# Extra TensorE warm-up matmuls between cross-attention and the expert loop, paced by the last group's scatter semaphore

A Trainium2 kernel in raw Bass, reviewed for correctness before it was run.

## The reference

~~~python
import numpy as np
import jax
import jax.numpy as jnp
def _softmax(x, axis=-1):
    return jax.nn.softmax(x, axis=axis)
def _gelu(x):
    return jax.nn.gelu(x, approximate=True)
def _silu(x):
    return jax.nn.silu(x)
def _sigmoid(x):
    return jax.nn.sigmoid(x)
def _layernorm(x, axis=-1, eps=1e-05):
    m = jnp.mean(x, axis=axis, keepdims=True)
    v = jnp.var(x, axis=axis, keepdims=True)
    return (x - m) / jnp.sqrt(v + eps)
def _scatter_add(tgt, idx, src, axis=0):
    return tgt.at[idx].add(src)
def _segment_sum(src, seg, n):
    return jax.ops.segment_sum(src, seg, n)
kernel_name = 'mk_decoder_preln_d1_seqx_r8_92bb44'
def setup_inputs(seed: int=0):
    np.random.seed(seed)
    _w = jnp.asarray
    def _rec_inputs():
        import jax
        import jax.numpy as jnp
        _rk = jax.random.key(seed)
        x = -0.0003929 + 0.9999 * jax.random.normal(jax.random.fold_in(_rk, 1), (8, 256, 256), jnp.float32)
        _lenS = 256 - jax.random.randint(jax.random.fold_in(_rk, 7), (8,), 0, max(1, 256 // 4) + 1, jnp.int32)
        _lenS2 = 64 - jax.random.randint(jax.random.fold_in(_rk, 8), (8,), 0, max(1, 64 // 4) + 1, jnp.int32)
        _ctx_1024P = jax.random.normal(jax.random.fold_in(_rk, 11), (8, 16, 128), jnp.float32)
        _ctx_1024c = jax.random.dirichlet(jax.random.fold_in(_rk, 511), 0.3 * jnp.ones((16,), jnp.float32), (8, 64))
        _ctx_1024t = jnp.einsum('bsk,bkd->bsd', _ctx_1024c, _ctx_1024P)
        _ctx_1024t = _ctx_1024t * jax.lax.rsqrt(jnp.mean(jnp.square(_ctx_1024t)) + 1e-12) * 0.953939
        ctx_1024 = -0.000494167 + 1.00018 * (_ctx_1024t + 0.3 * jax.random.normal(jax.random.fold_in(_rk, 611), (8, 64, 128), jnp.float32))
        _validS = jnp.arange(256)[None, :] < _lenS[:, None]
        _validS2 = jnp.arange(64)[None, :] < _lenS2[:, None]
        _causal = jnp.tril(jnp.ones((256, 256), dtype=bool))
        mask_BxS2_bf1 = jnp.ones((8, 64), dtype=bool)
        return (x, ctx_1024, mask_BxS2_bf1)
    x, ctx_1024, mask_BxS2_bf1 = _rec_inputs()
    def _L0_attn_setup():
        import jax, jax.numpy as jnp
        import numpy as np
        B, S, HID = (1, 512, 256)
        NH, NKV, D = (16, 4, 128)
        QPG = NH // NKV
        GROUP = (QPG + 2) * D
        TOTAL = NKV * GROUP
        key = jax.random.key(seed)
        k0, k1, k2 = jax.random.split(key, 3)
        x = jax.random.normal(k0, (B, S, HID), dtype=jnp.float32)
        weight_qkv = jax.random.normal(k1, (TOTAL, HID), dtype=jnp.float32) * 0.02
        weight_proj = jax.random.normal(k2, (HID, NH * D), dtype=jnp.float32) * 0.02
        return {'x': x, 'weight_qkv': weight_qkv, 'weight_proj': weight_proj}
    _L0_attn_all = _L0_attn_setup()
    _L0_attn_in = {k: v for k, v in _L0_attn_all.items() if k in ('weight_qkv', 'weight_proj')}
    del _L0_attn_all
    def _L0_xattn_setup():
        import jax, jax.numpy as jnp
        import numpy as np
        N_HEADS = 16
        N_KV_HEADS = 8
        HEAD_DIM = 128
        D_TEXT = 256
        D_VISION = 128
        GROUPS = N_HEADS // N_KV_HEADS
        key = jax.random.key(seed)
        ks = jax.random.split(key, 6)
        B, T_text, T_vis = (4, 256, 72)
        text_hidden = jax.random.normal(ks[0], (B, T_text, D_TEXT), dtype=jnp.float32)
        vision_tokens = jax.random.normal(ks[1], (B, T_vis, D_VISION), dtype=jnp.float32)
        vision_mask = jnp.ones((B, T_vis), dtype=bool)
        s = 0.02
        Wq = jax.random.normal(ks[2], (D_TEXT, N_HEADS * HEAD_DIM), dtype=jnp.float32) * s
        Wk = jax.random.normal(ks[3], (D_VISION, N_KV_HEADS * HEAD_DIM), dtype=jnp.float32) * s
        Wv = jax.random.normal(ks[4], (D_VISION, N_KV_HEADS * HEAD_DIM), dtype=jnp.float32) * s
        Wo = jax.random.normal(ks[5], (N_HEADS * HEAD_DIM, D_TEXT), dtype=jnp.float32) * s
        return {'text_hidden': text_hidden, 'vision_tokens': vision_tokens, 'vision_mask': vision_mask, 'Wq': Wq, 'Wk': Wk, 'Wv': Wv, 'Wo': Wo}
    _L0_xattn_all = _L0_xattn_setup()
    _L0_xattn_in = {k: v for k, v in _L0_xattn_all.items() if k in ('Wq', 'Wk', 'Wv', 'Wo')}
    del _L0_xattn_all
    def _L0_ffn_setup():
        import jax, jax.numpy as jnp
        import numpy as np
        NUM_EXPERTS = 8
        TOP_K = 2
        EMB = 256
        MLP = 512
        B, S = (4, 128)
        key = jax.random.key(seed)
        ks = jax.random.split(key, 5)
        scale_x = 1.0
        return {'x': jax.random.normal(ks[0], (B, S, EMB), dtype=jnp.float32), 'gate_kernel': jax.random.normal(ks[1], (EMB, NUM_EXPERTS), dtype=jnp.float32) / np.sqrt(EMB), 'w0_kernel': jax.random.normal(ks[2], (NUM_EXPERTS, EMB, MLP), dtype=jnp.float32) / np.sqrt(EMB), 'w1_kernel': jax.random.normal(ks[3], (NUM_EXPERTS, EMB, MLP), dtype=jnp.float32) / np.sqrt(EMB), 'wo_kernel': jax.random.normal(ks[4], (NUM_EXPERTS, MLP, EMB), dtype=jnp.float32) / np.sqrt(MLP)}
    _L0_ffn_all = _L0_ffn_setup()
    _L0_ffn_in = {k: v for k, v in _L0_ffn_all.items() if k in ('gate_kernel', 'w0_kernel', 'w1_kernel', 'wo_kernel')}
    del _L0_ffn_all
    return {'x': x, 'ctx_1024': ctx_1024, 'mask_BxS2_bf1': mask_BxS2_bf1, 'L0_attn_weight_qkv': _L0_attn_in['weight_qkv'], 'L0_attn_weight_proj': _L0_attn_in['weight_proj'], 'L0_xattn_Wq': _L0_xattn_in['Wq'], 'L0_xattn_Wk': _L0_xattn_in['Wk'], 'L0_xattn_Wv': _L0_xattn_in['Wv'], 'L0_xattn_Wo': _L0_xattn_in['Wo'], 'L0_ffn_gate_kernel': _L0_ffn_in['gate_kernel'], 'L0_ffn_w0_kernel': _L0_ffn_in['w0_kernel'], 'L0_ffn_w1_kernel': _L0_ffn_in['w1_kernel'], 'L0_ffn_wo_kernel': _L0_ffn_in['wo_kernel']}
def reference(x, ctx_1024, mask_BxS2_bf1, L0_attn_weight_qkv, L0_attn_weight_proj, L0_xattn_Wq, L0_xattn_Wk, L0_xattn_Wv, L0_xattn_Wo, L0_ffn_gate_kernel, L0_ffn_w0_kernel, L0_ffn_w1_kernel, L0_ffn_wo_kernel):
    import jax
    import jax.numpy as jnp
    def _L0_attn_ref(x, weight_qkv, weight_proj):
        import jax, jax.numpy as jnp
        import numpy as np
        B, S, HID = (1, 512, 256)
        NH, NKV, D = (16, 4, 128)
        QPG = NH // NKV
        GROUP = (QPG + 2) * D
        TOTAL = NKV * GROUP
        b, s, _ = x.shape
        qkv = jnp.einsum('bsh,ph->bsp', x, weight_qkv).reshape(b, s, NKV, GROUP)
        q = qkv[..., :QPG * D].reshape(b, s, NKV, QPG, D)
        k = qkv[..., QPG * D:(QPG + 1) * D]
        v = qkv[..., (QPG + 1) * D:]
        scale = 1.0 / jnp.sqrt(jnp.float32(D))
        scores = jnp.einsum('bsgqd,btgd->bgqst', q, k) * scale
        causal = jnp.tril(jnp.ones((s, s), dtype=bool))
        scores = jnp.where(causal, scores, jnp.finfo(scores.dtype).min)
        attn = jax.nn.softmax(scores, axis=-1)
        out = jnp.einsum('bgqst,btgd->bsgqd', attn, v)
        out = out.reshape(b, s, NH * D)
        return jnp.einsum('bse,he->bsh', out, weight_proj)
    def _L0_xattn_ref(text_hidden, vision_tokens, vision_mask, Wq, Wk, Wv, Wo):
        import jax, jax.numpy as jnp
        import numpy as np
        N_HEADS = 16
        N_KV_HEADS = 8
        HEAD_DIM = 128
        D_TEXT = 256
        D_VISION = 128
        GROUPS = N_HEADS // N_KV_HEADS
        B, T_text, _ = text_hidden.shape
        T_vis = vision_tokens.shape[1]
        scale = jnp.float32(np.sqrt(HEAD_DIM))
        q = (text_hidden @ Wq).reshape(B, T_text, N_HEADS, HEAD_DIM).transpose(0, 2, 1, 3)
        k = (vision_tokens @ Wk).reshape(B, T_vis, N_KV_HEADS, HEAD_DIM).transpose(0, 2, 1, 3)
        v = (vision_tokens @ Wv).reshape(B, T_vis, N_KV_HEADS, HEAD_DIM).transpose(0, 2, 1, 3)
        k = jnp.repeat(k, GROUPS, axis=1)
        v = jnp.repeat(v, GROUPS, axis=1)
        scores = jnp.einsum('bhtd,bhsd->bhts', q, k) / scale
        mask = vision_mask[:, None, None, :]
        scores = jnp.where(mask, scores, -jnp.inf)
        attn = jax.nn.softmax(scores, axis=-1)
        attn = jnp.nan_to_num(attn, nan=0.0)
        out = jnp.einsum('bhts,bhsd->bhtd', attn, v)
        out = out.transpose(0, 2, 1, 3).reshape(B, T_text, N_HEADS * HEAD_DIM)
        return out @ Wo
    def _L0_ffn_ref(x, gate_kernel, w0_kernel, w1_kernel, wo_kernel):
        import jax, jax.numpy as jnp
        import numpy as np
        NUM_EXPERTS = 8
        TOP_K = 2
        EMB = 256
        MLP = 512
        B, S = (4, 128)
        gate_logits = jnp.einsum('bsd,de->bse', x, gate_kernel)
        top_k_weights, top_k_indices = jax.lax.top_k(gate_logits, TOP_K)
        top_k_weights = jax.nn.softmax(top_k_weights.astype(jnp.float32), axis=-1).astype(x.dtype)
        one_hot = jax.nn.one_hot(top_k_indices, NUM_EXPERTS, dtype=x.dtype)
        combine = jnp.einsum('bsk,bske->bse', top_k_weights, one_hot)
        h0 = jnp.einsum('bsd,edm->bsem', x, w0_kernel)
        h1 = jnp.einsum('bsd,edm->bsem', x, w1_kernel)
        inter = jax.nn.silu(h0) * h1
        out = jnp.einsum('bse,bsem,emd->bsd', combine, inter, wo_kernel)
        return out
    x = x + _L0_attn_ref(_layernorm(x, axis=-1), L0_attn_weight_qkv, L0_attn_weight_proj)
    x = x + _L0_xattn_ref(_layernorm(x, axis=-1), ctx_1024, mask_BxS2_bf1, L0_xattn_Wq, L0_xattn_Wk, L0_xattn_Wv, L0_xattn_Wo)
    x = x + _L0_ffn_ref(_layernorm(x, axis=-1), L0_ffn_gate_kernel, L0_ffn_w0_kernel, L0_ffn_w1_kernel, L0_ffn_wo_kernel)
    return x
_drawn_inputs = setup_inputs
def setup_inputs(seed=0):
    import zlib
    import numpy as np
    out = dict(_drawn_inputs(seed))
    spreads = {}
    factors = {'L0_xattn_Wq': 4.371, 'L0_xattn_Wk': 3.76}
    for name, (base, spread) in spreads.items():
        noise = np.random.default_rng([zlib.crc32(name.encode()), seed]).standard_normal(out[name].shape)
        drawn = base * np.exp(spread * noise) if base else spread * noise
        out[name] = jnp.asarray(drawn.astype(out[name].dtype))
    for name, factor in factors.items():
        out[name] = (out[name] * factor).astype(out[name].dtype)
    return out
~~~

## The kernel before

This version passed the check below.

Parts that the change does not touch are left out, as marked.

~~~python
import math
from contextlib import ExitStack
import concourse.bass as bass
from concourse import mybir
F32 = mybir.dt.float32
F32R = mybir.dt.float32r
BF16 = mybir.dt.bfloat16
I32 = mybir.dt.int32
U8 = mybir.dt.uint8
ALU = mybir.AluOpType
ACT = mybir.ActivationFunctionType
AX_X = mybir.AxisListType.X
P = 128
EPS = 1e-5
NEG = -1e30
BIG = 3e38
BASE = 16512
class Split:
    def __init__(self, hi, lo):
        self.hi, self.lo = hi, lo
    def __getitem__(self, at):
        return Split(self.hi[at], self.lo[at])
    def view(self, pattern, **sizes):
        return Split(self.hi.rearrange(pattern, **sizes), self.lo.rearrange(pattern, **sizes))
def keep_busy(pe, out, square, times):
    for _ in range(times):
        pe.matmul(out, square, square, start=True, stop=True, skip_group_check=True)
# ... lines 28 to 44 left out
def self_attention(nc, cm, w_qkv, w_proj):
    S, HID, NT, D, HC = cm.S, cm.HID, cm.NT, P, cm.HC
    NH = w_proj.shape[1]
    NKV = (w_qkv.shape[2] // D - NH) // 2
    QPG = NH // NKV
    PAIRS, TP, TT = cm.PAIRS, cm.TP, cm.TT
    SCALE = float(D) ** -0.5
    UNITS = 2 * NH
    GROUPS = UNITS // QPG
    ALL = PAIRS * UNITS
    CW = P + 2 * P
    AFTER = 9
    LAG = 3
    x_all, ident, bank = cm.x_all, cm.ident, cm.bank
    hole, wide, high_end = cm.Room(cm, "a", cm.Z_AT, cm.KEEP_AT), cm.Room(cm, "a", cm.W_AT + 16384, cm.WO_AT), \
        cm.Room(cm, "a", cm.WO_AT + 4096, cm.END)
    def sem(name):
        return cm.sems.enter_context(nc.semaphore("a_" + name))
    nobody = hole.tile("nobody", [P, cm.ROW])
    causal = hole.tile("causal", [P, CW])
    prob = hole.tile("prob", [P, 3, CW])
    negmax = hole.tile("negmax", [P, 4, 2])
    rowsum = hole.tile("rowsum", [P, 4, 2])
    rinv = hole.tile("rinv", [P, 4, 2])
    ln_stats = hole.tile("ln_stats", [P, TT, 6])
    ln_mv = hole.tile("ln_mv", [P, TT, 2])
    ln_var = hole.tile("ln_var", [P, TT])
    ln_rstd = hole.tile("ln_rstd", [P, TT])
    minus_half = hole.tile("minus_half", [P, TT])
# ... lines 74 to 76 left out
    q_first = wide.tile("q_first", [P, QPG, 2, P])
    k_first = wide.tile("k_first", [P, NKV, 2, P])
# ... lines 79 to 81 left out
    stage = cm.Room(cm, "a", high_end.at, cm.END).tile("stage", [P, 6, 1024])
# ... lines 83 to 85 left out
    masked = high_end.tile("masked", [P, 2, CW])
    K_AT, V_AT, Q_AT = 0, NKV * D, 2 * NKV * D
# ... lines 88 to 90 left out
    PIECES = ["k", "q0", "v", "q1", "p0", "q2", "p1", "q3", "p2", "p3"]
# ... lines 92 to 149 left out
    STEPS = ALL + AFTER
# ... lines 151 to 201 left out
    def attention_gpsimd(pool):
        pool.memset(ident[:], 0.0).then_inc(ident_made, 1)
        pool.memset(causal[:], 0.0).then_inc(mask_made, 1)
        pool.wait_ge(ident_made, 1)
        pool.affine_select(out=ident[:], in_=ident[:], compare_op=ALU.not_equal, fill=1.0, base=0,
                           pattern=[[-1, P]], channel_multiplier=1).then_inc(ident_made, 1)
        pool.memset(minus_half[:], -0.5).then_inc(half_made, 1)
# ... lines 209 to 366 left out
    def attention_tensor(pe, tail):
# ... lines 368 to 379 left out
        def fill(name):
# ... lines 381 to 383 left out
            if what == "xt":
                for t in range(TT):
                    ins = pe.transpose(bank[n][:, t * P:(t + 1) * P], xn[:, t, name[2] * P:(name[2] + 1) * P],
                                       ident[:])
            elif what == "v":
                t = name[2]
# ... lines 390 to 408 left out
        def transposes(u):
            pe.wait_ge(prob_ready, 2 * (u + 1))
            wait_free(("t", u))
            for j in range(3):
                ins = pe.transpose(bank["t"][:, j * P:(j + 1) * P], prob[:, u % 3, j * P:(j + 1) * P], ident[:])
            ins.then_inc(full["t"], 1)
        def values(G):
# ... lines 416 to 442 left out
        pe.wait_ge(ident_made, 2)
        keep_busy(pe, bank["s0"][:, 0:P], ident[:], 20)
        pe.wait_ge(xn_ready, TT)
        fill(first[0][0])
# ... lines 447 to 525 left out
def cross_and_experts(nc, cm, mask, Wq, Wk, Wv, Wo, gate, w0, w1, we):
    HID, NT, HC, PAIRS, TP, TT, S = cm.HID, cm.NT, cm.HC, cm.PAIRS, cm.TP, cm.TT, cm.S
    D = P
    S2 = mask.shape[1]
    NH = Wq.shape[1]
    NG = Wk.shape[1] // D
    KP = 2 * S2
    SCALE = float(D) ** -0.5
    HALF = NH // 2 * S2
    NJ = NH * S2 // P
    NM = NH // 4 * HC
    x_all, ident, bank, slots, out = cm.x_all, cm.ident, cm.bank, cm.slots, cm.out
    WqT, wk, ctxT, keep_u8 = cm.WqT, cm.wk, cm.ctxT, cm.keep_u8
    E, MLP = w0.shape[0], w0.shape[2]
    MC = MLP // P
    ROW = cm.ROW
    ID, WEIGHT = HID, HID + 1
    TOKENS = NT * P
    REGION = TOKENS
    EMPTY = E * REGION
    TILES = 2 * NT + E - 1
    LAST = TILES - 1
    NEVER = -3e38
    PEEL, UNROLL, ROWBUFS = E - 1, 4, 4
    GROUPS = [(p * TT, TT) for p in range(PAIRS - 1)] + [(NT - TT, TT // 2), (NT - TT // 2, TT // 2)]
    GL = len(GROUPS) - 1
    group_of = {first + i: g for g, (first, n) in enumerate(GROUPS) for i in range(n)}
    def sem(name):
        return cm.sems.enter_context(nc.semaphore("b_" + name))
# ... lines 555 to 557 left out
    wo = w_room.tile("wo", [P, NH, HID])
    VW_even = w_room.split("VW0", [P, NG, 2, HID])
    M = w_room.split("M", [P, HC, 2, NH, S2])
    VW = [VW_even, w_room.split("VW1", [P, NG, 2, HID])]
    wo_room = room(cm.WO_AT + 4096, cm.PT_HI_AT)
    kT = wo_room.tile("kT", [P, NG, KP])
    early = room(wo_room.at, wo_room.at + NG * KP * 4)
    keep = early.tile("keep", [P, PAIRS * KP])
    share = early.tile("share", [P, P])
    vT = wo_room.tile("vT", [P, NG, KP])
    wv = wo_room.tile("wv", [P, NG * D])
    xnT = wo_room.split("xnT", [P, HC, TP])
    pT_lo = wo_room.tile("pT_lo", [P, 2, NJ, P], F32R)
    pT = Split(room(cm.PT_HI_AT, cm.XN_AT).tile("pT_hi", [P, 2, NJ, P], F32R), pT_lo)
    xn = room(cm.XN_AT, cm.PROB_AT).tile("xn", [P, TT, HID])
    prob = room(cm.PROB_AT, cm.END).tile("prob", [P, 2, NH * S2])
    small = room(cm.SMALL_AT, cm.W_AT)
    bias_at = small.at
    bias = small.tile("bias", [P, PAIRS * KP], F32R)
    share_r = small.tile("share_r", [P, P], F32R)
    rowmax = small.tile("rowmax", [P, 2, NH])
    rowsum = small.tile("rowsum", [P, 2, NH])
    rinv = small.tile("rinv", [P, 2, NH])
    ln_stats = small.tile("ln_stats", [P, TT, 6])
    ln_mv = small.tile("ln_mv", [P, TT, 2])
    ln_var = small.tile("ln_var", [P, TT])
    ln_rstd = small.tile("ln_rstd", [P, TT])
    minus_half = small.tile("minus_half", [P, TT])
    g_stats = small.tile("g_stats", [P, TT, 6])
    g_mv = small.tile("g_mv", [P, TT, 2])
    g_var = small.tile("g_var", [P, TT])
    g_rstd = small.tile("g_rstd", [P, TT])
    g_shift = small.tile("g_shift", [P, TT])
    gate_w = small.tile("gate", [P, HC, E])
    experts = small.tile("experts", [P, TT, E])
    onehot = small.tile("onehot", [P, 2, TT, E])
    taken = small.tile("taken", [P, NT, E], BF16)
    sofar = small.tile("sofar", [P, E], BF16)
    sums = small.tile("sums", [P, E])
    earlier = small.tile("earlier", [P, P], BF16)
    ones = small.tile("ones", [P, P], BF16)
    top = small.tile("top", [P, 2, TT])
    chosen = small.tile("chosen", [P, TT])
    gap = small.tile("gap", [P, TT])
    gap_plus = small.tile("gap_plus", [P, TT])
    second = small.tile("second", [P, TT])
    pos = small.tile("pos", [P, 2, TT])
    pos_i = small.tile("pos_i", [P, len(GROUPS), 2, TT], I32)
    small = room(max(cm.KEEP_AT, small.at), cm.W_AT)
    logits = small.tile("logits", [P, TT, E])
    work = small.tile("work", [P, TT, E])
    pair_bytes = TT * HID * 4
    packed_bytes = TT * ROW * 4
    zone_z = room(cm.Z_AT, cm.SMALL_AT).tile("packed_z", [P, TT, ROW])
    zone_x = room(0, packed_bytes).tile("packed_x", [P, TT, ROW])
    zone_y = room(packed_bytes, 2 * packed_bytes).tile("packed_y", [P, TT, ROW])
    zone_n = room(cm.XN_AT, cm.END).tile("packed_n", [P, TT, ROW])
# ... lines 615 to 617 left out
    rowsT = [room(at, cm.END).tile("rowsT%d" % g, [P, HC, n * P])
             for g, (at, (_, n)) in enumerate(zip(rowsT_at, GROUPS))]
    late = room(cm.CTX_AT, cm.Z_AT)
    steps_of = late.tile("steps_of", [P, E, NT])
    numbers = late.tile("numbers", [P, TILES])
    before = late.tile("before", [P, E, E])
    tiles_cmp = late.tile("tiles_cmp", [P, E, NT])
    tile_sums = late.tile("tile_sums", [P, E, E])
    tiles = late.tile("tiles", [P, E])
    start_of = late.tile("start_of", [P, E])
    end_of = late.tile("end_of", [P, E])
    base = late.tile("base", [P, E])
    table = room(cm.X_AT + 2 * pair_bytes, cm.X_AT + 3 * pair_bytes)
    begun = table.tile("begun", [P, TILES, E])
    passed = table.tile("passed", [P, TILES, E])
    place = table.tile("place", [P, TILES, E])
    late = room(bias_at, bias_at + 2048)
    expert_of = late.tile("expert_of", [P, TILES], I32)
    row_of = late.tile("row_of", [P, TILES], I32)
    expert_f = late.tile("expert_f", [P, TILES])
    row_f = late.tile("row_f", [P, TILES])
    W_all = room(cm.W_AT, cm.WO_AT).tile("W", [P, 2 * E, 2, HC * MLP], F32R)
    W = Split(W_all[:, :, 0, :], W_all[:, :, 1, :])
    We = room(cm.WO_AT, cm.PT_HI_AT).tile("We", [P, E, MC, HID])
    rows = room(cm.Z_AT, cm.SMALL_AT).tile("rows", [P, ROWBUFS, ROW])
    loop = room(cm.PT_HI_AT, cm.XN_AT)
    xT = loop.split("xT", [P, 2, HC, P])
    y = loop.tile("y", [P, 2, HID])
    interT = room(cm.PROB_AT + 4096, cm.END).tile("interT", [P, 2, MC, P])
    loop = room(cm.X_AT, cm.IDENT_AT)
    sil = loop.tile("sil", [P, 2, MLP])
    inter = loop.tile("inter", [P, 2, MLP])
# ... lines 650 to 666 left out
    sofar_ready = sem("sofar_ready")
    scattered = [sem("scattered%d" % g) for g in range(len(GROUPS))]
    late_consts, table_ready = sem("late_consts"), sem("table_ready")
    w_loaded = [sem("w_loaded%d" % e) for e in range(E)]
# ... lines 671 to 676 left out
    row_added = sem("row_added")
    H0_BANKS, H1_BANKS, XT_BANK, IT_BANK, Y_BANK = ("q", "t"), ("s0", "s1"), "o0", "o1", "y0"
    MASK_AT = cm.last_step - 6
    tail = {cm.last_step - 1: [("k", 0, 0)], cm.last_step: [("k", 0, 1)]}
# ... lines 681 to 731 left out
    SLOTS = [(p, t) for p in range(PAIRS) for t in range(TT)] + [(PAIRS, 0), (PAIRS, 1)]
    ROT = {0: ("s0", "s1", "y1"), 1: ("q", "t", "y1")}
# ... lines 734 to 736 left out
    READER = {"k": "act", "v": "act", "rt": "act", "gate": "act", "rank": "dve", "count": "dve"}
# ... lines 738 to 800 left out
    with nc.Block() as block:
        @block.sync
        def _(sp):
# ... lines 804 to 836 left out
            for g, (_, n) in enumerate(GROUPS):
                sp.wait_ge(scattered[g], 16 * 2 * n)
            def load_rows(q, j):
                wait_added(sp, q, j, 1 - ROWBUFS)
# ... lines 841 to 850 left out
        def _(pool):
# ... lines 852 to 872 left out
            def ids(g):
# ... lines 874 to 878 left out
                if g == 2:
                    pool.wait_ge(scattered[0], 16 * 2 * TT)
                    pool.wait_ge(full[order.bank(("gate", 1, 0))], order.full(("gate", 1, 0)))
                if g == GL - 1:
                    pool.wait_ge(scattered[1], 16 * 2 * TT)
                if g == GL:
                    for last in (("t", PAIRS - 1, TT - 2, 1), ("gate", GL - 1, 0)):
# ... lines 886 to 891 left out
            def scatter(g, k, of=None):
# ... lines 893 to 903 left out
                for t in of or range(n):
                    pool.indirect_dma_start(slots[:, :], bass.IndirectOffsetOnAxis(pos_i[:, g, k, t:t + 1], 0),
                                            rows_of[:, t, :], None).then_inc(scattered[g], 16)
            power(0)
            pool.memset(ones[:], 1.0).then_inc(consts, 1)
# ... lines 909 to 963 left out
        def _(act):
# ... lines 965 to 979 left out
            def pack(g):
# ... lines 981 to 983 left out
                if g == 2:
                    act.wait_ge(scattered[0], 16 * 2 * TT)
                if g == 3:
                    act.wait_ge(scattered[1], 16 * 2 * TT)
                act.wait_ge(g_shift_ready, g + 1)
                for rows_of, done in zip(packed[g], (rows_packed, rows_again)):
# ... lines 990 to 1065 left out
            def copy_it(q, j):
                act.wait_ge(it_full, count(q, j, 1))
                act.activation(interT[:, j % 2, :, :].rearrange("p c n -> p (c n)"), bank[IT_BANK][:], ACT.Copy)\
                    .then_inc(it_copied, 1)
            def copy_hi(q, j):
# ... lines 1071 to 1076 left out
        def _(dve):
# ... lines 1078 to 1224 left out
            def weigh_again(g):
                dve.wait_ge(scattered[g], 16 * TT)
                dve.tensor_copy(packed[g][0][:, :, WEIGHT], second[:]).then_inc(second_weight, 1)
            def tile_table():
# ... lines 1229 to 1342 left out
            def copy_lo(q, j):
                dve.wait_ge(xt_hi, count(q, j, 1))
                dve.tensor_tensor(xT.lo[:, j % 2, :, :].rearrange("p c n -> p (c n)"), bank[XT_BANK][:, 0:HC * P],
                                  xT.hi[:, j % 2, :, :].rearrange("p c n -> p (c n)").bitcast(F32),
                                  ALU.subtract).then_inc(xt_lo, 1)
            def copy_y(q, j):
                dve.wait_ge(y_full, count(q, j, 1))
                wait_added(dve, q, j, -1)
                dve.tensor_scalar(y[:, j % 2, :], bank[Y_BANK][:, 0:HID], rows[:, j % ROWBUFS, WEIGHT:WEIGHT + 1],
                                  None, ALU.mult).then_inc(y_copied, 1)
            def run(q, j):
                if j == 0 and q is None:
                    copy_lo(None, 0)
                if q is not None or j < LAST:
                    copy_lo(q, j + 1)
                dve.wait_ge(h1_full, count(q, j, 1))
                dve.wait_ge(silu_done, count(q, j, 1))
                dve.tensor_tensor(inter[:, j % 2, :], bank[H1_BANKS[j % 2]][:], sil[:, j % 2, :], ALU.mult)\
                    .then_inc(inter_done, 1)
                if q is not None or j > 0:
                    copy_y(q, j - 1)
                if q is None and 2 * j + 6 < 2 * E:
                    split_lo(2 * j + 6, 2 * j + 7)
            all_tiles(dve, run)
            copy_y(None, LAST)
        @block.tensor
        def _(pe):
            def wait_free(name):
                prior = order.before(name)
                if prior is None:
                    cm.bank_done(pe, order.bank(name))
                elif prior[0] == "s":
                    pe.wait_ge(shifted, 2 * (prior[1] * TT + prior[2]) + prior[3] + 1)
                elif prior[0] == "y":
                    pe.wait_ge(y_added, prior[1] * TT + prior[2] + 1)
                else:
                    pe.wait_ge(free[order.bank(prior)], order.free(prior))
            def copied(name):
                pe.wait_ge(free[order.bank(name)], order.free(name))
            def fill(name):
                what, p, i = name
                n = order.bank(name)
                wait_free(name)
                if what == "xt":
                    if i == 0:
                        pe.wait_ge(xn_ready, (p + 1) * TT)
                    for t in range(TT):
                        ins = pe.transpose(bank[n][:, t * P:(t + 1) * P], xn[:, t, i * P:(i + 1) * P], ident[:])
                elif what in ("k", "v"):
                    if what == "v" and p == 0 and i == 0:
                        pe.wait_ge(wv_loaded, 16)
                    w = {"k": wk, "v": wv}[what]
                    for j in range(4):
                        g = 4 * i + j
                        ins = pe.matmul(bank[n][:, j * P:(j + 1) * P], w[:, g * D:(g + 1) * D],
                                        ctxT[:, p * KP:(p + 1) * KP], start=True, stop=True, skip_group_check=True)
                elif what == "m":
                    if i == 0:
                        copied(("k", p, 0))
                        copied(("k", p, 1))
                    for j in range(4):
                        h, c = 4 * (i // HC) + j, i % HC
                        ins = pe.matmul(bank[n][:, j * P:(j + 1) * P], WqT[:, h, c * P:(c + 1) * P],
                                        kT[:, h // 2, :], start=True, stop=True, skip_group_check=True)
                elif what == "vw":
                    if i == 0:
                        copied(("v", p, 0))
                        copied(("v", p, 1))
                        if p == 0:
                            pe.wait_ge(wo_loaded, 16)
                    for b in range(2):
                        for h in range(2):
                            ins = pe.matmul(bank[n][h * S2:(h + 1) * S2, b * HID:(b + 1) * HID],
                                            vT[:, i, b * S2:(b + 1) * S2], wo[:, 2 * i + h, :],
                                            start=True, stop=True, skip_group_check=True)
                elif what == "rt":
                    ins = transpose_rows(p, i, bank[n])
                elif what == "gate":
                    ins = gate_logits(p, bank[n])
                elif what == "rank":
                    ins = ranks(p, bank[n])
                else:
                    ins = counts(bank[n])
                ins.then_inc(full[n], 1)
            def transpose_rows(g, i, b):
                first, n = GROUPS[g]
                pe.wait_ge(rows_packed, first + n)
                for c in ((i,) if n == TT else range(HC)):
                    for t in range(n):
                        at = (c * n + t) * P if n < TT else t * P
                        ins = pe.transpose(b[:, at:at + P], packed[g][0][:, t, c * P:(c + 1) * P], ident[:])
                return ins
            def gate_logits(g, b):
                n = GROUPS[g][1]
                for c in range(HC if n == TT else 1):
                    copied(("rt", g, c))
                if g == 0:
                    pe.wait_ge(gate_loaded, 16)
                for t in range(n):
                    for c in range(HC):
                        ins = pe.matmul(b[:, t * E:(t + 1) * E], rowsT[g][:, c, t * P:(t + 1) * P], gate_w[:, c, :],
                                        start=c == 0, stop=c == HC - 1, skip_group_check=True)
                return ins
            def ranks(g, b):
                first, n = GROUPS[g]
                pe.wait_ge(taken_ready, g + 1)
                here = taken[:, first:first + n, :].rearrange("p t e -> p (t e)")
                if g == 0:
                    pe.wait_ge(consts, E + 4)
                pe.matmul(b[:, 0:n * E], earlier[:], here, start=True, stop=False, skip_group_check=True)
                if g > 0:
                    pe.wait_ge(sofar_ready, g)
                    pe.matmul(b[:, 0:n * E].rearrange("p (t e) -> p t e", e=E), ones[:],
                              sofar[:].unsqueeze(1).to_broadcast([P, n, E]), start=False, stop=False,
                              skip_group_check=True)
                for s in range(1, n):
                    ins = pe.matmul(b[:, s * E:n * E], ones[:], here[:, 0:(n - s) * E], start=False, stop=s == n - 1,
                                    skip_group_check=True)
                return ins
            def counts(b):
                first, n = GROUPS[GL]
                pe.matmul(b[:, 0:E], ones[:], sofar[:], start=True, stop=False, skip_group_check=True)
                for t in range(first, first + n):
                    ins = pe.matmul(b[:, 0:E], ones[:], taken[:, t, :], start=False, stop=t == first + n - 1,
                                    skip_group_check=True)
                return ins
            def scores(p, t):
                if (p, t) == (0, 0):
                    pe.wait_ge(mask_ready, 2)
                    pe.wait_ge(share_ready, 1)
                if t == 0:
                    for c in range(HC):
                        copied(("xt", p, c))
                    for i in range(NM):
                        copied(("m", p, i))
                b = t // 2
                for j in range(2):
                    n = order.bank(("s", p, t, j))
                    wait_free(("s", p, t, j))
                    for c in range(HC):
                        mm3(pe, bank[n][:], xnT[:, c, t * P:(t + 1) * P],
                            M[:, c, b, 8 * j:8 * j + 8, :].view("p h s -> p (h s)"), c == 0, False)
                    at = p * KP + b * S2
                    masked = bias[:, at:at + S2].unsqueeze(1).to_broadcast([P, NH // 2, S2])
                    pe.matmul(bank[n][:].rearrange("p (h s) -> p h s", s=S2), share_r[:], masked,
                              start=False, stop=True, skip_group_check=True).then_inc(full[n], 1)
            def transposes(p, t):
                pe.wait_ge(prob_ready, p * TT + t + 1)
                for j in range(2):
                    n = order.bank(("t", p, t, j))
                    wait_free(("t", p, t, j))
                    for i in range(4):
                        at = (4 * j + i) * P
                        ins = pe.transpose(bank[n][:, i * P:(i + 1) * P], prob[:, t % 2, at:at + P], ident[:])
                    ins.then_inc(full[n], 1)
            def outputs(p, t):
                b = t // 2
                n = order.bank(("y", p, t))
                wait_free(("y", p, t))
                for j in range(2):
                    copied(("t", p, t, j))
                if t == 0:
                    for g in range(NG):
                        copied(("vw", p, g))
                for j in range(NJ):
                    ins = mm3(pe, bank[n][:, 0:HID], pT[:, t % 2, j, :], VW[p % 2][:, j, b, :], j == 0, j == NJ - 1)
                ins.then_inc(full[n], 1)
            def tail_fills(s):
                for name in tail.get(s, []):
                    if name == ("k", 0, 0):
                        pe.wait_ge(ctx_masked, 1)
                    fill(name)
            cm.attention_tensor(pe, tail_fills)
            for name in start:
                fill(name)
            for p, t in SLOTS:
                if p < PAIRS:
                    scores(p, t)
                if fills_first(p, t):
                    for name in early_fills(p, t):
                        fill(name)
                if earlier_tile(p, t, 2):
                    outputs(*earlier_tile(p, t, 2))
                if fills_first(p, t):
                    for name in late_fills(p, t):
                        fill(name)
                    if earlier_tile(p, t, 1):
                        transposes(*earlier_tile(p, t, 1))
                else:
                    for name in fills_at(p, t, 0):
                        fill(name)
                    if t < 3 and earlier_tile(p, t, 1):
                        transposes(*earlier_tile(p, t, 1))
                    if (p, t) == (PAIRS, 1):
                        keep_busy(pe, bank[IT_BANK][:, 0:P], ident[:], 16)
                    for name in fills_at(p, t, 1):
                        fill(name)
                    if t == 3:
                        transposes(*earlier_tile(p, t, 1))
            keep_busy(pe, bank[IT_BANK][:, 0:P], ident[:], 36)
            def xt(q, j):
                n = j // ROWBUFS + 1
                pe.wait_ge(rows_loaded[j % ROWBUFS], 16 * n if q is None else q * 16 + 16 * n)
                wait(pe, xt_lo, q, j, 0)
                for c in range(HC):
                    ins = pe.transpose(bank[XT_BANK][:, c * P:(c + 1) * P], rows[:, j % ROWBUFS, c * P:(c + 1) * P],
                                       ident[:])
                ins.then_inc(xt_full, 1)
            def expert(q, j):
                return pe.value_load(expert_of[0:1, bass.ds(count(q, j), 1)], min_val=0, max_val=E - 1)
            def hidden(q, j, e, half_of, banks, done):
                for c in range(HC):
                    w = Split(*[a[:, bass.ds(e * 2 + half_of, 1), c * MLP:(c + 1) * MLP]
                                .rearrange("p a n -> p (a n)") for a in (W.hi, W.lo)])
                    ins = mm3(pe, bank[banks[j % 2]][:], xT[:, j % 2, c, :], w, c == 0, c == HC - 1)
                ins.then_inc(done, 1)
            def it(q, j):
                pe.wait_ge(inter_done, count(q, j, 1))
                for m in range(MC):
                    ins = pe.transpose(bank[IT_BANK][:, m * P:(m + 1) * P], inter[:, j % 2, m * P:(m + 1) * P],
                                       ident[:])
                ins.then_inc(it_full, 1)
            def outputs_of(q, j, e):
                pe.wait_ge(it_copied, count(q, j, 1))
                wait(pe, y_copied, q, j, 0)
                for m in range(MC):
                    w = We[:, bass.ds(e, 1), m, :].rearrange("p a n -> p (a n)")
                    ins = pe.matmul(bank[Y_BANK][:, 0:HID], interT[:, j % 2, m, :], w,
                                    start=m == 0, stop=m == MC - 1)
                ins.then_inc(y_full, 1)
            pe.wait_ge(table_ready, 2)
            xt(None, 0)
            def run(q, j):
                e = expert(q, j)
                pe.wait_ge(xt_lo, count(q, j, 1))
                wait(pe, inter_done, q, j, -1)
                if j <= PEEL:
                    pe.wait_ge(w_lo, min(2 * (j + 1), 2 * E))
                hidden(q, j, e, 0, H0_BANKS, h0_full)
                if q is not None or j > 0:
                    it(q, j - 1)
                hidden(q, j, e, 1, H1_BANKS, h1_full)
                if q is not None or j < LAST:
                    xt(q, j + 1)
                if q is None and j == 1:
                    pe.wait_ge(we_loaded, 16 * (E - 2))
                if q is None and j == PEEL - 1:
                    pe.wait_ge(we_last_loaded, 16 * 2)
                if q is not None or j > 0:
                    outputs_of(q, j - 1, expert(q, j - 1))
            all_tiles(pe, run)
            it(None, LAST)
            outputs_of(None, LAST, expert(None, LAST))
class Room:
    def __init__(self, cm, prefix, at, end):
        self.cm, self.prefix, self.at, self.end = cm, prefix, at, end
    def tile(self, name, shape, dt=F32):
        size = (2 if dt is BF16 else 1 if dt is U8 else 4) * math.prod(shape[1:])
        made = self.cm.nc.alloc_sbuf_tensor_at(self.prefix + "_" + name, shape, dt, offset=BASE + self.at)
        self.at += -(-size // 32) * 32
        assert self.at <= self.end, (name, self.at, self.end)
        return made
    def split(self, name, shape):
        return Split(self.tile(name + "_hi", shape, F32R), self.tile(name + "_lo", shape, F32R))
def decoder_layer(nc, x, ctx_in, mask, w_qkv, w_proj, Wq, Wk, Wv, Wo, gate, w0, w1, wo, out):
    cm = Common()
    cm.nc, cm.Room = nc, Room
    cm.x, cm.out = x, out
    cm.B, cm.S, cm.HID = x.shape
    cm.HC = cm.HID // P
    cm.NT = cm.B * cm.S // P
    cm.PAIRS = cm.B // 2
    cm.TP = 2 * cm.S
    cm.TT = cm.TP // P
    cm.ROW = cm.HID + 2
    E, tokens = w0.shape[0], cm.NT * P
    packed = cm.TT * cm.ROW * 4
    cm.X_AT = 64
    cm.IDENT_AT = cm.X_AT + cm.NT * cm.HID * 4
    cm.CTX_AT = cm.IDENT_AT + P * 4
    cm.Z_AT = cm.CTX_AT + cm.PAIRS * P * 4
    cm.SMALL_AT = cm.Z_AT + packed
    cm.W_AT = 28512
    cm.KEEP_AT = cm.W_AT - cm.PAIRS * P
    cm.WO_AT = cm.W_AT + 131072
    cm.PT_HI_AT = cm.WO_AT + 32768
    cm.XN_AT = cm.PT_HI_AT + 8192
    cm.PROB_AT = cm.XN_AT + 4096
    cm.END = cm.PROB_AT + 8192
    with ExitStack() as ctx:
        cm.sems = ctx
        cm.bank = {n: ctx.enter_context(nc.psum_tensor("bank_" + n, [P, 512], F32))
                   for n in ("q", "t", "s0", "s1", "o0", "o1", "y0", "y1")}
        cm.x_all = Room(cm, "x", cm.X_AT, cm.IDENT_AT).tile("all", [P, cm.NT, cm.HID])
        cm.ident = Room(cm, "x", cm.IDENT_AT, cm.CTX_AT).tile("ident", [P, P])
        cm.slots = nc.dram_tensor("slots", [E * tokens + P, cm.ROW], F32).ap()
        cross_width = cm.PAIRS * 2 * mask.shape[1]
        cm.WqT = Room(cm, "x", cm.W_AT, cm.WO_AT).tile("WqT", [P, Wq.shape[1], cm.HID])
        cm.wk = Room(cm, "x", cm.WO_AT, cm.END).tile("wk", [P, Wk.shape[1]])
        cm.ctxT = Room(cm, "x", cm.CTX_AT, cm.Z_AT).tile("ctxT", [P, cross_width])
        cm.keep_u8 = Room(cm, "x", cm.KEEP_AT, cm.W_AT).tile("keep_u8", [P, cross_width], U8)
        cm.cross_loaded = ctx.enter_context(nc.semaphore("cross_loaded"))
        cm.cleared = ctx.enter_context(nc.semaphore("cleared"))
        def load_cross_inputs(eng):
            for to, of in ((cm.WqT[:], Wq), (cm.ctxT[:], ctx_in),
                           (cm.keep_u8[:], mask.rearrange("(a b) s -> a (b s)", a=1).to_broadcast([P, cross_width]))):
                eng.dma_start(to, of).then_inc(cm.cross_loaded, 16)
        def load_cross_keys(eng):
            eng.dma_start(cm.wk[:], Wk).then_inc(cm.cross_loaded, 16)
        cm.load_cross_inputs, cm.load_cross_keys = load_cross_inputs, load_cross_keys
        self_attention(nc, cm, w_qkv, w_proj)
        cross_and_experts(nc, cm, mask, Wq, Wk, Wv, Wo, gate, w0, w1, wo)
_INS = ['x', 'ctx_1024', 'mask_BxS2_bf1', 'L0_attn_weight_qkv', 'L0_attn_weight_proj', 'L0_xattn_Wq', 'L0_xattn_Wk',
        'L0_xattn_Wv', 'L0_xattn_Wo', 'L0_ffn_gate_kernel', 'L0_ffn_w0_kernel', 'L0_ffn_w1_kernel',
        'L0_ffn_wo_kernel']
_TOKENS, _SPARE = 8 * 256, 128
_OUTS = [((_TOKENS + _SPARE, 256), 'float32')]
def laid_out(inputs):
    import numpy as np
    got = {name: np.asarray(inputs[name]) for name in _INS}
    b, s, hid = got["x"].shape
    proj = got["L0_attn_weight_proj"]
    heads = proj.shape[1] // P
    groups = (got["L0_attn_weight_qkv"].shape[0] // P - heads) // 2
    by_group = got["L0_attn_weight_qkv"].T.reshape(hid // P, P, groups, -1, P).transpose(1, 0, 2, 3, 4)
    q, k, v = by_group[:, :, :, :-2], by_group[:, :, :, -2], by_group[:, :, :, -1]
    got["L0_attn_weight_qkv"] = np.concatenate([a.reshape(P, hid // P, -1) for a in (k, v, q)], axis=2)
    got["L0_attn_weight_proj"] = proj.T.reshape(heads, P, hid).transpose(1, 0, 2)
    got["L0_xattn_Wq"] = got["L0_xattn_Wq"].T.reshape(-1, P, hid).transpose(1, 0, 2)
    got["ctx_1024"] = got["ctx_1024"].reshape(-1, P).T
    return got
def kernel(**inputs):
    import numpy as _np
    import concourse.bacc as _bacc
    from concourse import mybir as _mybir
    from concourse.bass_utils import run_bass_kernel_spmd as _run
    nc = _bacc.Bacc("TRN2", target_bir_lowering=False, num_devices=1)
    inputs = laid_out(inputs)
    arrays, args = {}, []
    for name in _INS:
        a = _np.ascontiguousarray(inputs[name])
        if a.dtype.kind == "b":
            a = a.view(_np.uint8)
        arrays[f"in_{name}_dram"] = a
        args.append(nc.dram_tensor(f"in_{name}_dram", a.shape, _mybir.dt.from_np(a.dtype), kind="ExternalInput").ap())
    for i, (shape, dtype) in enumerate(_OUTS):
        dt = _mybir.dt.from_np(_np.dtype(dtype))
        args.append(nc.dram_tensor(f"out_{i}_dram", shape, dt, kind="ExternalOutput").ap())
    decoder_layer(nc, *args)
    r = _run(nc, [arrays], core_ids=[0])
    return r.results[0]["out_0_dram"][:_TOKENS].reshape(8, 256, 256)
~~~

## The change

After the last attention and routing work, TensorE sits idle until the final token group's rows have been scattered to DRAM and the first rows are loaded back. The change spreads filler matmuls over that gap. After the existing 36 it waits for the first completed scatter of the last group and issues 20 more, then waits for all four scatters and issues 14 more. This should keep the PE clock from being throttled, so the expert loop's first matmuls run at full rate.

~~~diff
--- before.py
+++ after.py
@@ -1539,8 +1539,12 @@
                         fill(name)
                     if t == 3:
                         transposes(*earlier_tile(p, t, 1))
             keep_busy(pe, bank[IT_BANK][:, 0:P], ident[:], 36)
+            pe.wait_ge(scattered[GL], 16)
+            keep_busy(pe, bank[IT_BANK][:, 0:P], ident[:], 20)
+            pe.wait_ge(scattered[GL], 16 * 4)
+            keep_busy(pe, bank[IT_BANK][:, 0:P], ident[:], 14)
             def xt(q, j):
                 n = j // ROWBUFS + 1
                 pe.wait_ge(rows_loaded[j % ROWBUFS], 16 * n if q is None else q * 16 + 16 * n)
                 wait(pe, xt_lo, q, j, 0)
~~~

## The check

The check is the build for the chip, then a run in the instruction-level simulator with its race detector on. The run must end, and the outputs must be finite and agree with the reference within bounds. The ways it can end:

A. it passes
B. a data race: two accesses to the same memory (SBUF, PSUM or DRAM) that nothing orders, a PSUM bank conflict among them
C. a semaphore race: a wait that different increments can meet, or an increment or clear that is not ordered with a wait and can change what the wait sees
D. deadlock or hang: instructions wait on each other for ever, whether the build finds the cycle, the simulator stops, or the run times out
E. NaN or inf turns up in an output or on the way
F. wrong values: finite, but they differ from the reference by more than the check allows
G. a read of memory that was never written or still holds another tile's data, or an access out of bounds
H. the build refuses the kernel: no space, an operand or instruction that the hardware rules do not allow, or a check of the builder such as low-precision accumulation
I. the chip stops the program with an error

## The review, before the run

**What the change touches.** It adds two TensorE waits on `scattered[GL]` and 34 matmuls into `bank[IT_BANK][:, 0:P]`. No SBUF tile, DRAM access or increment is added.

**Deadlock.** Safe.
- HID is 256, S is 256 and there are 8 batches, so PAIRS = 4, TT = 4 and GROUPS has five entries. GL = 4 and its n = TT // 2 = 2.
- `scatter` issues one indirect DMA per `k` and `t`, each with `.then_inc(scattered[g], 16)`. Group GL therefore reaches 2 * 2 * 16 = 64, and `16 * 4` is exactly that total. SP already waits for it with `sp.wait_ge(scattered[g], 16 * 2 * n)`.
- TensorE already depended on this total through `rows_loaded` in `xt(None, 0)`, because SP waits for every group before the row loads. The routing fills that feed the last scatter come earlier in TensorE's program, so no cycle appears.

**PSUM bank.** Safe. `IT_BANK` is "o1". The line just before the change already writes the same columns with 36 matmuls. The next other use is `it(None, 0)`, later on the same in-order engine. ACT reads the bank only after `it_full`. Nothing new can read or write it in between.

**Operand.** Safe. `ident` lies between IDENT_AT and CTX_AT. The room of `sil` and `inter` ends at IDENT_AT and that of `late` starts at CTX_AT, so it stays intact; the loop uses it for transposes too.

**Values.** Safe. Each filler matmul is identity times identity with `start=True`, and the first real transpose overwrites the result. Nothing reads the filler, so no NaN or wrong value can come from it.

**Build.** Safe. The matmul form is the one `keep_busy` already uses, and both waits are constants.

**The semaphore waits.** `pe.wait_ge(scattered[GL], 16)` deserves the least trust. The scatter loop is `for t in of or range(n)`, with every DMA incrementing the same `scattered[g]`. Nothing in the loop waits for one DMA before the next is issued. With n = 2, at least the two DMAs of one `k` can be in flight together, and possibly all four.

A value of 16 out of 64 then names no particular DMA. It can be reached by the t = 0 scatter, by the t = 1 scatter, or by partial completions of several. The Trainium skill page "DMA: Bandwidth & Descriptors" says that each DMA's engines post their increments independently. It adds that two DMAs in flight on one semaphore can meet a wait meant for one of them, and asks for one semaphore per in-flight slot. Being issued from the same Pool queue does not order their completions.

The rest of the kernel avoids that ambiguity. There is one `scattered` semaphore per group, one `w_loaded` per expert and one `rows_loaded` per buffer. The other visible `scattered` waits are for full totals, apart from `weigh_again`, which waits for `16 * TT`. That value is the whole first round of a four-tile group. The second round should be held behind `second_weight`, though that wait is in an omitted part. The new wait for 16 has no such phase boundary behind it.

That the wait only paces filler matmuls makes it harmless to data. A detector that judges whether a wait has one determined set of increments would still object. The second wait, for 64, is the full total and is unambiguous.

**What stays open.** The body of `scatter` is partly omitted, and `of` allows single-tile calls. If Pool waited for the first scatter's completion before issuing the second, the value 16 would be determined. If the detector treats one Pool queue as ordered, the version would also pass. No shown line supports either.

Chances: A 0.22, B 0.02, C 0.72, D 0.02, E 0.00, F 0.01, G 0.00, H 0.01, I 0.00.

Forecast: C.

## The result

The version failed with a semaphore race.

~~~text
SemaphoreRace: PE (I-10364) waits for semaphore $209 b_scattered4 >= 16, which can be met by Pool (I-1142) (incremented it to 16) and also by Pool (I-1153) (incremented it to 64): on hardware the wait may pass after either.
~~~

## The repair

A later version passed the same check. Against the failing version:

~~~diff
--- before.py
+++ after.py
@@ -1533,22 +1533,20 @@
                         fill(name)
                     if t < 3 and earlier_tile(p, t, 1):
                         transposes(*earlier_tile(p, t, 1))
                     if (p, t) == (PAIRS, 1):
                         keep_busy(pe, bank[IT_BANK][:, 0:P], ident[:], 16)
                     for name in fills_at(p, t, 1):
                         fill(name)
                     if t == 3:
                         transposes(*earlier_tile(p, t, 1))
-            keep_busy(pe, bank[IT_BANK][:, 0:P], ident[:], 36)
-            pe.wait_ge(scattered[GL], 16)
-            keep_busy(pe, bank[IT_BANK][:, 0:P], ident[:], 20)
-            pe.wait_ge(scattered[GL], 16 * 4)
+            keep_busy(pe, bank[IT_BANK][:, 0:P], ident[:], 52)
+            pe.wait_ge(scattered[GL], 16 * 2 * GROUPS[GL][1])
             keep_busy(pe, bank[IT_BANK][:, 0:P], ident[:], 14)
             def xt(q, j):
                 n = j // ROWBUFS + 1
                 pe.wait_ge(rows_loaded[j % ROWBUFS], 16 * n if q is None else q * 16 + 16 * n)
                 wait(pe, xt_lo, q, j, 0)
                 for c in range(HC):
                     ins = pe.transpose(bank[XT_BANK][:, c * P:(c + 1) * P], rows[:, j % ROWBUFS, c * P:(c + 1) * P],
                                        ident[:])
                 ins.then_inc(xt_full, 1)
~~~

## Why

**The lines.** The fault is the first of the two added waits, `pe.wait_ge(scattered[GL], 16)`, on a semaphore whose increments come from several DMAs.

**Who increments it.** `scatter` runs `for t in of or range(n):` and ends every indirect DMA with `.then_inc(scattered[g], 16)`. With PAIRS = 4 and TT = 4, `GROUPS` has five entries, so GL is 4, which matches the tool's name `b_scattered4`. The last group has n = TT // 2 = 2 tiles, and each tile is scattered for two values of `k`. That makes four DMAs of 16, and the semaphore ends at 64.

**How the message arises.** In the order seen by the simulator, the four increments bring the count to 16, 32, 48 and 64. The wait for 16 asks for one quarter of that.

The tool names two increments that could satisfy it: the one that took the count to 16 and the one that took it to 64. By those values they are the first and last of the four. Nothing visible in the scatter loop makes Pool wait for one DMA before issuing the next, and the tool holds that the last can meet the wait as well as the first. So 16 does not identify one DMA, and the wait may pass after different events.

A wait for 64 is different. It needs every increment, so the order in which they land does not matter.

**The repair.** It removes `pe.wait_ge(scattered[GL], 16)`. That is the cure: no wait by TensorE on a partial count of `scattered[GL]` remains, so the ambiguity is gone rather than hidden. Nothing downstream relied on it. The data dependence still goes through SP, which waits for every group's total with `sp.wait_ge(scattered[g], 16 * 2 * n)` before the row loads, and `xt` then waits on `rows_loaded`.

The price is pacing. None of the filler matmuls before the remaining wait is now held until a first scatter, as 20 of them were.

**Lines unrelated to the fault.**
- `16 * 4` becomes `16 * 2 * GROUPS[GL][1]`. The value is 64 either way; the new spelling follows the group's size. Since the repaired version passes with it, the full-total wait was not the problem.
- The filler count goes from 36 plus 20 to a single 52. This changes timing only.
- The final 14 filler matmuls are the same.

**What the evidence does not settle.** The message names only the increments to 16 and 64, so it does not say how the two in between are ordered. Parts of `scatter` are left out. No run shows whether the filler keeps the PE clock up, in either version.

## On a chip

Probably no harm to the outputs: the wait could pass after a different scatter, or after a mix of engine increments from several scatters, as the Trainium skill page "DMA: Bandwidth & Descriptors" describes. By the code this wait only times filler matmuls into a bank that nothing reads until it is rewritten, and the row data is guarded by SP's wait for the full total, so only the moment of the warm-up would vary. No chip run is shown.

## The review in hindsight

The review forecast the right letter and named the right line. The deciding step was to count the group's increments, 2 * 2 * 16 = 64, set the two new waits against that total, and note that "A value of 16 out of 64 then names no particular DMA." It separated this from the wait for 64, which it called unambiguous; the repaired version passes with a wait of that same value.

It also kept apart two questions that are easily merged: whether the wait protects any data, and whether it is determined. It found that the wait protects nothing and still forecast the failure.

It left open whether omitted lines of `scatter` order the DMAs. The tool's pair, the increments to 16 and to 64, answers that for the first and last of the four: the tool found no order between them.

## What to carry to other kernels

When a wait is added on a semaphore that several DMAs increment, count the full total and compare it with the waited value. For a partial value, check whether something holds back the DMAs beyond that count until the earlier ones have completed; being issued from one queue does not order their completions. The race detector can object even when the wait merely paces filler work, so consider the full total or a separate semaphore for the single DMA.
